# A change to a kernel

A Trainium2 kernel in raw Bass. Each change is traced through the code before it is run; then its result is given, and at the end why.

## The inputs

From the reference program:

~~~python
kernel_name = 'mk_cond_resid_d4_seqx_r4_b38c88'
~~~

The reference program's inputs, by name, type and shape:

~~~text
x: float32 [128, 64, 256]
cond_1024: float32 [128, 256]
itok_BxS_2_50255: int32 [128, 64]
L0_cond_W_z: float32 [256, 256]
L0_cond_U_z: float32 [256, 256]
L0_cond_C_z: float32 [256, 256]
L0_cond_b_z: float32 [256]
L0_cond_W_r: float32 [256, 256]
L0_cond_U_r: float32 [256, 256]
L0_cond_C_r: float32 [256, 256]
L0_cond_b_r: float32 [256]
L0_cond_W: float32 [256, 256]
L0_cond_U: float32 [256, 256]
L0_cond_C: float32 [256, 256]
L0_cond_b: float32 [256]
L1_cond_time_maa_k: float32 [256]
L1_cond_time_maa_r: float32 [256]
L1_cond_w_recept: float32 [256, 256]
L1_cond_w_key: float32 [16, 256, 512]
L1_cond_w_value: float32 [16, 512, 256]
L2_cond_W: float32 [256, 512]
L2_cond_b: float32 [256]
L2_cond_alpha: float32 [256]
L3_cond_Wx: float32 [256, 256]
L3_cond_Wh: float32 [256, 256]
L3_cond_b: float32 [256]
~~~

## The kernel

This version passes the check below. Parts that the changes do not touch are left out, as marked.

~~~python
import numpy as np
from contextlib import ExitStack
import concourse.bass as bass
import concourse.mybir as mybir
F32 = mybir.dt.float32
F32R = mybir.dt.float32r
I32 = mybir.dt.int32
ALU = mybir.AluOpType
ACT = mybir.ActivationFunctionType
AX = mybir.AxisListType
P = 128
B, T, D = 128, 64, 256
K = D // P
W = K * B
NP = T // 2
E, F = 16, 512
C = B * T // E
FT = F // P
ST = C // P
NSLOT = E * C
# ... lines 21 to 24 left out
U_R, U_Z, U_H, L2_H, L3_H = range(5)
S_R, S_Z, S_H, S_REC, S_L2, S_L3 = range(6)
# ... lines 27 to 34 stand in the diff
def exists(m, end=NP, start=0):
    return end > 2 if not isinstance(m, int) else start <= m < end
def build(nc, x, cond, ids, cmats, mats, smats, vecs, w_key, w_value, out, rows, yrows):
    with ExitStack() as ctx:
        scope = [ctx]
        def sb(name, shape, dt=F32):
            return scope[0].enter_context(nc.sbuf_tensor(name, shape, dt))
        def sem(name):
            return ctx.enter_context(nc.semaphore(name))
        bank = [ctx.enter_context(nc.psum_tensor(f"bank{i}", [P, 512], F32)) for i in range(8)]
        def pair_of(bk):
            return bk[:, :].rearrange("p (o s b) -> p o s b", o=K, s=2)
        xs = sb("xs", [P, (T + 1) * W])
        wm = sb("wm", [P, 5, K, D])
        wr = sb("wr", [P, 6, 2, K, D], F32R)
# ... lines 50 to 56 stand in the diff
        xrs = [sb("xrs", [P, 2, 2, K, B], F32R)]
        phases = ctx.enter_context(ExitStack())
        scope[0] = phases
        wkv = sb("wkv", [P, 2, 2, K * F])
        ein = sb("ein", [P, ST, D])
        with ExitStack() as phase:
# ... lines 63 to 68 stand in the diff
            carry = sb("carry", [P, E * T])
            count = sb("count", [P, E * T])
# ... lines 71 to 74 left out
            row_more = sb("row_more", [P, LATE - 4, D])
# ... lines 76 to 78 left out
        with ExitStack() as phase:
# ... lines 80 to 90 left out
            row = sb("row", [P, 4, D])
        with ExitStack() as phase:
# ... lines 93 to 97 left out
            yo = sb("yo", [P, 2, ST, D])
        phases.close()
        with ExitStack() as phase:
# ... lines 101 to 105 left out
            yrow = sb("yrow", [P, 4, D])
            x2s = sb("x2s", [P, 2, 2, K, B], F32R)
            x3s = sb("x3s", [P, 2, 2, K, B], F32R)
            h2 = sb("h2", [P, 2, W])
            h3 = sb("h3", [P, 4, W])
            leak = sb("leak", [P, K])
            g2 = sb("g2", [P, W])
# ... lines 113 to 116 left out
        um_in, wrest_in = sem("um_in"), sem("wrest_in")
        ws_in = [sem(f"ws_in_{g}") for g in "rzh"]
# ... lines 119 to 124 stand in the diff
        ws_hi, ws_lo = sem("ws_hi"), sem("ws_lo")
        x_hi, x_lo = sem("x_hi"), sem("x_lo")
# ... lines 127 to 129 left out
        seeded = [sem(f"seeded_{g}") for g in "rzh"]
        r_mm, z_mm, c_mm = sem("r_mm"), sem("z_mm"), sem("c_mm")
# ... lines 132 to 138 stand in the diff
        key_hi, value_hi, key_lo, value_lo = sem("key_hi"), sem("value_hi"), sem("key_lo"), sem("value_lo")
        einT_mm, ein_hi, ein_lo = sem("einT_mm"), sem("ein_hi"), sem("ein_lo")
        h_mm, rel_ready, sq_ready = sem("h_mm"), sem("rel_ready"), sem("sq_ready")
# ... lines 142 to 148 stand in the diff
        x2_ready, x2_hi, x2_lo = sem("x2_ready"), sem("x2_hi"), sem("x2_lo")
        x3_ready, x3_hi, x3_lo = sem("x3_ready"), sem("x3_hi"), sem("x3_lo")
# ... lines 151 to 159 stand in the diff
            if isinstance(n, int) and n < FIRST:
# ... lines 161 to 164 left out
        def at(t):
            return bass.ds(t * W + W, W)
        def pair(n, before=0):
            return bass.ds(n * 2 * W + (1 - before) * W, 2 * W)
        def half(k):
# ... lines 170 to 183 stand in the diff
                pair_c(2 * i, 0, i, True)
                pair_c(2 * i + 1, 1, i, True)
            for n in range(2 * full, 2 * full + 2):
                pair_c(n, n % 2, n // 2, True)
            with eng.Fori(full + 1, NP // 2 - 2) as i:
                pair_c(2 * i, 0, i, False)
                pair_c(2 * i + 1, 1, i, False)
            for n in range(NP - AHEAD, NP + 2):
                pair_c(n, n % 2, n // 2, True)
        block = ctx.enter_context(nc.Block())
        @block.sync
        def _(sp):
            sp.dma_start(xs[:, pair(0)], x[:, 0:2 * W]).then_inc(x0_in, 16)
            sp.dma_start(wsrc[:, S_Z, :, :], smats[:, S_Z, :, :]).then_inc(ws_in[S_Z], 16)
# ... lines 198 to 213 left out
            sp.dma_start(wm[:, L2_H:L3_H + 1, :, :], mats[:, L2_H:L3_H + 1, :, :]).then_inc(wrest_in, 16)
            def load_kv(e, u):
                sp.dma_start(wkv[:, u, 0, :], w_key[:, bass.ds(e * K * F, K * F)]).then_inc(kv_in[u], 16)
                sp.dma_start(wkv[:, u, 1, :], w_value[:, bass.ds(e * FT * D, FT * D)]).then_inc(kv_in[u], 16)
            def load_rows(e, u):
                sp.dma_start(ein[:, :, :],
                             rows[bass.ds(e * C, C), :].rearrange("(s p) d -> p s d", p=P)).then_inc(ein_in[u], 16)
            def store(e, u):
                sp.wait_ge(o_ready, (e + 1) * 2)
                sp.dma_start(yrows[bass.ds(e * C, C), :].rearrange("(s p) d -> p s d", p=P),
                             yo[:, u, :, :]).then_inc(y_out[u], 16)
            load_kv(0, 0)
            load_kv(1, 1)
# ... lines 227 to 232 stand in the diff
                for u in range(2):
                    sp.wait_ge(key_lo, 2 * n + u - 1)
                    sp.wait_ge(value_lo, 2 * n + u - 1)
                    load_kv(2 * n + u, u)
# ... lines 237 to 244 stand in the diff
                sp.dma_start(out[:, bass.ds(n * 2 * W, 2 * W)], xs[:, pair(n)]).then_inc(stored[q], 16)
            store_x3(0, 0, 0)
            store_x3(1, 1, 0)
            with sp.Fori(1, NP // 2 - 1) as i:
# ... lines 249 to 261 stand in the diff
            MISC, TR = bank[6], bank[7]
            def prod32(dst, w, rhs, start=False, ready=None):
                for k in range(K):
                    if ready:
                        pe.wait_ge(ready[0], ready[1] + k + 1)
                    for o in range(K):
                        mm = pe.matmul(dst(o), w[:, k, o * P:(o + 1) * P], rhs(k),
                                       start=start and o == 0 and k == 0, stop=k == K - 1, skip_group_check=True)
                return mm
            def receptance(n, p, bk, banks):
                pe.wait_ge(xr_lo, n + 1)
                wait_past(pe, rec_sig, n + 1 - banks)
                prod_split(bk, S_REC, split_of(xrs[p])).then_inc(rec_mm, 1)
            def prod_split(bk, m, rhs, first=0, last=6 * K, seeds=False):
                passes = [(o, k, a, b) for o in range(K) for k in range(K) for a, b in ((HI, HI), (HI, LO), (LO, HI))]
                for o, k, a, b in passes[first:last]:
                    mm = pe.matmul(pair_of(bk)[:, o, :, :], wr[:, m, a, k, o * P:(o + 1) * P], rhs(b, k),
                                   start=not seeds and (o, k, a, b) == (0, 0, HI, HI), stop=False, skip_group_check=True)
                return mm
            def step_of(bk, s):
                return lambda o: pair_of(bk)[:, o, s, :]
            def keep_warm(count, w, bk=5):
# ... lines 284 to 292 stand in the diff
                pe.wait_ge(cm_in[g], 16)
                prod32(lambda o: gates[g][1][:, half(o)], wc[:, g, :, :], lambda k: xs[:, half(k)], True)\
                    .then_inc(v_mm, 1)
            def count_before():
                pe.wait_ge(consts, 4)
                pe.wait_ge(total_ready, 1)
                pe.matmul(MISC[:, 0:E], lower[:, :], total[:, :], start=True, stop=True).then_inc(before_mm, 1)
            def turn_rows(t):
                pe.wait_ge(xk_ready, t + 1)
                wait_past(pe, row_ready, t)
                for k in range(K):
                    mm = pe.transpose(TR[:, k * P:(k + 1) * P], xk[:, half(k)], ident[:, :])
                mm.then_inc(tr_mm, 1)
# ... lines 306 to 313 left out
            def pair_a(n, q):
                xn = split_of(xsp[:, 1 - q, :, :, :, :])
                for s in range(2):
# ... lines 317 to 321 left out
                    for g, (m, done) in enumerate(((U_R, r_mm), (U_Z, z_mm), (U_H, c_mm))):
                        if s == 0 and isinstance(n, int) and n == 1:
                            pe.wait_ge(cond_in[g], 1)
# ... lines 325 to 332 stand in the diff
                            if more and s == 1:
                                project_x(1, n + 1, 1 - q, xn, 6, 10)
                        rhs = (lambda k: rg[:, k, :]) if g == 2 else (lambda k: h[:, s, half(k)])
# ... lines 336 to 362 left out
            TT, HB, OB = bank[0:2], bank[2:4], bank[4:8]
            def turn_in(e, u, n):
                pe.wait_ge(ein_in[u], (n + 1) * 16)
                wait_past(pe, ein_lo, e * K)
                for k in range(K):
                    for s in range(ST):
                        mm = pe.transpose(TT[k][:, s * P:(s + 1) * P], ein[:, s, k * P:(k + 1) * P], ident[:, :])
                    mm.then_inc(einT_mm, 1)
            def hidden(e, u):
                pe.wait_ge(key_lo, e + 1)
                for f in range(FT):
                    wait_past(pe, rel_ready, e * FT + f - 1)
                    for k in range(K):
                        if f == 0:
                            pe.wait_ge(ein_lo, e * K + k + 1)
                        for a, b in ((HI, HI), (HI, LO), (LO, HI)):
# ... lines 379 to 385 stand in the diff
                    pe.wait_ge(hid_lo, e * FT + f + 1)
                    for s in range(ST):
                        for a, b in ((HI, HI), (HI, LO), (LO, HI)):
                            mm = pe.matmul(OB[2 * u + s // 2][:, (s % 2) * D:(s % 2 + 1) * D],
# ... lines 390 to 402 stand in the diff
            pe.wait_ge(rec_sig, EARLY)
            experts(0)
            with pe.Fori(1, E // 2 - 1) as i:
                experts(i)
            experts(E // 2 - 1, last=True)
            G, Q, REC, Y = bank[0:2], bank[2:4], bank[4:6], bank[6:8]
            def turn_y(n, q, s, count):
                if s == 0:
                    wait_past(pe, ry_ready, n - 1)
                pe.wait_ge(gath[2 * q + s], count * 16)
                for k in range(K):
                    mm = pe.transpose(Y[q][:, s * W + k * B:s * W + (k + 1) * B],
# ... lines 415 to 421 stand in the diff
                prod_split(Q[q], S_L3, split_of(x3s)).then_inc(x3_used, 1)
            def step3(t, q, s):
# ... lines 424 to 435 stand in the diff
                if exists(n + 1):
                    proj2(n + 1, 1 - q)
# ... lines 438 to 447 left out
                if exists(n + 3) and not full:
                    turn_y(n + 3, 1 - q, 1, i + 2 + q)
                if ahead and exists(n + RA, start=RA):
                    receptance(n + RA, parity(q), REC[parity(q)], 2)
# ... lines 452 to 460 stand in the diff
            def own_wait():
                act.wait_ge(zeros_set, 1)
            act.dma_start(xs[:, 0:W], cond).then_inc(c_in, 16)
            for m in ORDER:
                act.dma_start(wc[:, m, :, :], cmats[:, m, :, :]).then_inc(cm_in[m], 16)
            act.wait_ge(zeros_set, 1)
            act.activation(warm[:, :], zeros[:, 0:1], ACT.Sigmoid).then_inc(warmed, 1)
            gates = [bank[0:2], bank[2:4], bank[4:6]]
            MISC, TR = bank[6], bank[7]
# ... lines 470 to 500 left out
            def high_xr(n, src, p, bufs):
                act.wait_ge(xr_ready, n + 1)
                wait_past(act, rec_mm, n + 1 - bufs)
                act.activation(xrs[p][:, HI, :, :, :].rearrange("p s k b -> p (s k b)"), xr[src][:, :], ACT.Copy)\
                   .then_inc(xr_hi, 1)
            def receptance(n, bk):
                own_wait()
                act.wait_ge(rec_mm, n + 1)
                act.activation(rr_of(n).rearrange("p (s k b) -> p k s b", s=2, k=K), pair_of(bk), ACT.Sigmoid)\
                   .then_inc(rec_sig, 1)
# ... lines 511 to 530 left out
            def pair_a(n, q, i):
# ... lines 532 to 565 left out
            def seed_first(g):
                act.wait_ge(v_mm, ORDER.index(g) + 1)
                conditioning(g, lambda k: pair_of(gates[g][0])[:, k, :, :]).then_inc(seeded[g], 1)
# ... lines 569 to 571 left out
            for g in ORDER:
                act.wait_ge(ws_in[g], 16)
                split_matrix(g)
                act.wait_ge(vec_in, 16)
                seed_first(g)
            for n in range(4):
                pair_a(n, n % 2, n // 2)
            with act.Fori(2, NP // 2 - 2) as i:
                pair_a(2 * i, 0, i)
                pair_a(2 * i + 1, 1, i)
            for n in range(NP - 4, NP):
                pair_a(n, n % 2, n // 2)
            receptance(1, MISC)
# ... lines 585 to 590 left out
            TT, HB, OB = bank[0:2], bank[2:4], bank[4:8]
# ... lines 592 to 600 left out
            def expert(e, u, sent, ahead, last=False):
                if not last:
                    high_value(e + 1, 1 - u, sent + u)
                for f in range(FT):
                    act.wait_ge(h_mm, e * FT + f + 1)
                    wait_past(act, sq_ready, e * FT + f - 1)
# ... lines 607 to 612 left out
                if isinstance(e, int) and e == 0:
                    high_xr(EARLY, 0, 0, 1)
                if ahead is not None:
                    high_key(e + 2, u, ahead)
# ... lines 617 to 625 stand in the diff
            expert(0, 0, 0, 1)
            expert(1, 1, 0, 1)
            with act.Fori(1, E // 2 - 1) as i:
                expert(2 * i, 0, i, i + 1)
                expert(2 * i + 1, 1, i, i + 1)
# ... lines 631 to 637 stand in the diff
            def flat(t, c):
                return t[:, c, :, :, :].rearrange("p s k b -> p (s k b)")
            def high_x2(n):
                own_wait()
                act.wait_ge(x2_ready, n + 1)
                wait_past(act, x2_used, n)
                act.activation(flat(x2s, HI), xs[:, pair(n)], ACT.Copy).then_inc(x2_hi, 1)
            def high_x3(n):
                own_wait()
# ... lines 647 to 656 stand in the diff
                    act.wait_ge(pre_ready, 2 * t + k + 1)
                    act.activation(h2[:, s, half(k)], pre[:, half(k)], ACT.Tanh).then_inc(h2_ready, 1)
            def state3(t, q, s, i):
                wait_past(act, summed[q], i * 16)
                act.wait_ge(p3_mm, t + 1)
                for k in range(K):
# ... lines 663 to 669 stand in the diff
                    gate2(2 * n, q, 0)
                if exists(n - 2):
                    state3(2 * n - 4, q, 0, i - 1)
# ... lines 673 to 680 left out
                if exists(n + 2):
                    high_x2(n + 2)
                if exists(n):
# ... lines 684 to 707 stand in the diff
            def running(part):
                ones = onehot[:, :, :].rearrange("p e t -> p (e t)")
                some = slice(part * E * T // 2, (part + 1) * E * T // 2)
                if part == 0:
                    dve.wait_ge(consts, 2)
                link(dve.tensor_tensor_scan(count[:, some], carry[:, some], ones[:, some], 0.0, ALU.mult, ALU.add))
                if part == 0:
                    return
                count3 = count[:, :].rearrange("p (e t) -> p e t", t=T)
                dve.tensor_copy(total[:, :], count3[:, :, T - 1:T].rearrange("p e t -> p (e t)"))\
                   .then_inc(total_ready, 1)
            def place(part):
# ... lines 720 to 736 left out
            def low(dst, src, high, done):
                dve.tensor_tensor(dst, src, high.bitcast(F32), ALU.subtract).then_inc(done, 1)
            def low_matrix(m):
                dve.wait_ge(ws_hi, m + 1 if m > 2 else ORDER.index(m) + 1)
                low(wr[:, m, LO, :, :], wsrc[:, m, :, :], wr[:, m, HI, :, :], ws_lo)
            def low_x(n, q):
# ... lines 743 to 754 stand in the diff
                dve.tensor_tensor(bk[:, :], bk[:, :], v2[:, g, :, :, :].rearrange("p k s b -> p (k s b)"),
                                  ALU.add).then_inc(cond_in[g], 1)
            def mix(t, u):
                dve.wait_ge(dx_ready, t + 1)
                wait_past(dve, tr_mm, t)
# ... lines 760 to 763 left out
            def low_key(e, u):
                dve.wait_ge(key_hi, e + 1)
                part = [wkr[:, u, c, :, :].rearrange("p a b -> p (a b)") for c in (HI, LO)]
                low(part[LO], wkv[:, u, 0, :], part[HI], key_lo)
            def low_value(e, u):
                dve.wait_ge(value_hi, e + 1)
                part = [wvr[:, u, c, :, :].rearrange("p a b -> p (a b)") for c in (HI, LO)]
                low(part[LO], wkv[:, u, 1, :], part[HI], value_lo)
            def mix_r(n, p, bufs):
                dve.wait_ge(dx2_ready, n + 1)
                wait_past(dve, xr_lo, n + 1 - bufs)
                xr3, dx3 = (v[p][:, :].rearrange("p (s k b) -> p s k b", s=2, k=K) for v in (xr, dx2))
                x3 = xs[:, pair(n)].rearrange("p (s k b) -> p s k b", s=2, k=K)
                for k in range(K):
                    a = dve.scalar_tensor_tensor(xr3[:, :, k, :], dx3[:, :, k, :], vec[:, V_MR, k:k + 1],
                                                 x3[:, :, k, :], ALU.mult, ALU.add)
                a.then_inc(xr_ready, 1)
            def deltas(n, p):
                dve.tensor_tensor(dx2[p][:, :], xs[:, pair(n, before=1)], xs[:, pair(n)], ALU.subtract)\
                   .then_inc(dx2_ready, 1)
            def low_xr(n, src, p):
                dve.wait_ge(xr_hi, n + 1)
# ... lines 786 to 793 stand in the diff
                    mix_r(0, 0, 1)
                if t == T - 4:
                    low_xr(0, 0, 0)
                if t == T - 3:
                    mix_r(1, 0, 1)
                if t == T - 2:
                    low_key(0, 0)
                    low_xr(1, 0, 0)
            def pair_a(n, q):
                for s in range(2):
                    t = 2 * n + s
                    hp, hn = h[:, s, :], h[:, 1 - s, :]
                    if isinstance(t, int) and t == 0:
                        dve.wait_ge(z_sig, 1)
                        dve.wait_ge(c_tanh, 1)
# ... lines 809 to 814 stand in the diff
                    for k in range(K):
                        dve.tensor_tensor(rg[:, k, :], rg[:, k, :], hp[:, half(k)], ALU.mult).then_inc(rh_ready, 1)
                    dve.wait_ge(z_sig, t + 1)
                    dve.scalar_tensor_tensor(wh[:, :], zg[:, :, :].rearrange("p k b -> p (k b)"), 1.0, hp,
                                             ALU.subtract, ALU.mult).then_inc(wh_ready, 1)
# ... lines 820 to 823 left out
                    dve.tensor_tensor(c, zg[:, :, :].rearrange("p k b -> p (k b)"), c, ALU.mult).then_inc(ph_ready, 1)
# ... lines 825 to 858 left out
            TT = bank[0:2]
# ... lines 860 to 893 left out
            expert(E - 1, 1, last=True)
# ... lines 895 to 905 stand in the diff
            dve.tensor_copy(h3[:, 3, :], xs[:, 0:W]).then_inc(h3_ready, 1)
            def flat(t, c):
                return t[:, c, :, :, :].rearrange("p s k b -> p (s k b)")
            def gate_y(n, q):
                dve.wait_ge(yT_mm, 2 * n + 2)
# ... lines 911 to 917 stand in the diff
                low(flat(x3s, LO), xs[:, pair(n)], flat(x3s, HI), x3_lo)
            def add_y(n):
                dve.wait_ge(ry_ready, n + 1)
                dve.tensor_tensor(xs[:, pair(n)], xs[:, pair(n)], rr_of(n), ALU.add).then_inc(x2_ready, 1)
            def inner(t, s):
                for k in range(K):
                    dve.wait_ge(g_sig, 2 * t + k + 1)
                    dve.tensor_tensor(gz[:, half(k)], g2[:, half(k)], xs[:, bass.ds(t * W + W + k * B, B)], ALU.mult)\
                       .then_inc(gz_ready, 1)
                dve.wait_ge(h2_ready, 2 * t + 2)
                for k in range(K):
                    dve.wait_ge(gz_ready, 2 * t + k + 1)
                    dve.scalar_tensor_tensor(pre[:, half(k)], h2[:, 1 - s, half(k)], leak[:, k:k + 1], gz[:, half(k)],
                                             ALU.mult, ALU.add).then_inc(pre_ready, 1)
            def add_h2(t, s):
# ... lines 933 to 938 stand in the diff
                    low_x3(n - 1)
                if exists(n + 2):
                    gate_y(n + 2, q)
# ... lines 942 to 951 left out
                if exists(n):
                    add_h2(2 * n + 1, 1)
                if ahead and exists(n + RA + 1, start=RA + 1):
# ... lines 955 to 965 stand in the diff
                pool.wait_ge(zeros_set, 1)
# ... lines 967 to 970 left out
            pool.memset(ident[:, :], 0.0).then_inc(const_step, 1)
# ... lines 972 to 977 left out
            pool.affine_select(ident[:, :], ident[:, :], pattern=[[-1, P]], compare_op=ALU.not_equal, fill=1.0,
                               base=0, channel_multiplier=1).then_inc(consts, 1)
# ... lines 980 to 1030 stand in the diff
                deltas(n, 0, 1)
            def gather(n, q, s, done):
# ... lines 1033 to 1052 stand in the diff
                if exists(n - 2, end=NP - 1):
                    add_h3(n - 2, q, i - 1)
# ... lines 1055 to 1062 stand in the diff
           L0_cond_U_r, L0_cond_C_r, L0_cond_b_r, L0_cond_W, L0_cond_U, L0_cond_C, L0_cond_b,
           L1_cond_time_maa_k, L1_cond_time_maa_r, L1_cond_w_recept, L1_cond_w_key, L1_cond_w_value,
# ... lines 1065 to 1071 left out
    smats = [L0_cond_W_r, L0_cond_W_z, L0_cond_W, a(L1_cond_w_recept).T, l2[D:], L3_cond_Wx]
# ... lines 1073 to 1089 left out
    rows = nc.dram_tensor("rows", (NSLOT, D), F32, kind="Internal").ap()
    yrows = nc.dram_tensor("yrows", (NSLOT + 1, D), F32, kind="Internal").ap()
# ... lines 1092 to 1095 left out
~~~

## The check

Each version is built for the chip and then run in the instruction-level simulator with its race detector on. The run must end, and the outputs must be finite and agree with the reference within bounds. A version can fail by a data race, a semaphore race, a deadlock, NaN or inf, wrong values, a read of memory that it has not written, or a refusal by the build. The simulator fills memory that was never written with NaN and refuses most reads of bytes that still belong to an earlier tile. The race detector takes semaphore waits and drains, with what follows from them, as order. Queue order serves between TensorE's matmuls and transposes, except in the row-tile case below; on another engine it does not order a compute instruction's write after an earlier compute instruction's read, whatever the distance. It also counts as data races, when nothing orders them, two engines on one PSUM bank and 32-partition quadrant, reads included; two matmuls from different row tiles of one tiling mode into one bank and quadrant; and two Pool instructions in which different Q7 cores both read or both write the same 16 partitions, the cores being counted from each operand's start partition. A wait on an engine's compute instruction covers its earlier compute instructions. Most reads of SBUF or PSUM bytes last written under another tensor's name are refused, padding included.

## Change 1, to the kernel above

~~~diff
--- before.py
+++ after.py
@@ -27,8 +27,9 @@
 HI, LO = 0, 1
 AHEAD = 4
 EARLY = 4
-RA = 10
-LATE = 6
+RA = 9
+SLOTS = 6
+LATE = 10
 def wait_past(eng, sem, count):
     if not isinstance(count, int) or count > 0:
         eng.wait_ge(sem, count)
@@ -50,7 +51,6 @@
         vec = sb("vec", [P, NVEC, K])
         ident = sb("ident", [P, P])
         slot_i = sb("slot_i", [P, T], I32)
-        idx = sb("idx", [P, 4], I32)
         rr = sb("rr", [P, EARLY, 2 * W])
         dx2 = [sb("dx2", [P, 2 * W])]
         xr = [sb("xr", [P, 2 * W])]
@@ -63,6 +63,7 @@
             scope[0] = phase
             wc = sb("wc", [P, 3, K, D])
             zeros = sb("zeros", [P, D])
+            zeros_r = sb("zeros_r", [P, D], F32R)
             warm = sb("warm", [P, 1])
             onehot = sb("onehot", [P, E, T])
             eidx = sb("eidx", [P, E, T])
@@ -119,6 +120,7 @@
         zfill, zeros_set = sem("zfill"), sem("zeros_set")
         consts, const_step, warmed = sem("consts"), sem("const_step"), sem("warmed")
         leak_ready = sem("leak_ready")
+        prime_set = sem("prime_set")
         route_step = sem("route_step")
         total_ready, before_mm, slots_ready = sem("total_ready"), sem("before_mm"), sem("slots_ready")
         v_mm, v_ready = sem("v_mm"), sem("v_ready")
@@ -132,7 +134,7 @@
         r_sig, z_sig, c_tanh = sem("r_sig"), sem("z_sig"), sem("c_tanh")
         rh_ready, wh_ready, ph_ready = sem("rh_ready"), sem("wh_ready"), sem("ph_ready")
         x1_ready, dx_ready, xk_ready = sem("x1_ready"), sem("dx_ready"), sem("xk_ready")
-        tr_mm, row_ready, idx_ready = sem("tr_mm"), sem("row_ready"), sem("idx_ready")
+        tr_mm, row_ready = sem("tr_mm"), sem("row_ready")
         scat = [sem(f"scat{i}") for i in range(4)]
         kv_in = [sem("kv_in0"), sem("kv_in1")]
         ein_in = [sem("ein_in0"), sem("ein_in1")]
@@ -142,7 +144,8 @@
         hid_hi, hid_lo = sem("hid_hi"), sem("hid_lo")
         o_mm, o_ready = sem("o_mm"), sem("o_ready")
         y_out = [sem("y_out0"), sem("y_out1")]
-        idy_ready = sem("idy_ready")
+        o_half, y_half, wz_in = sem("o_half"), sem("y_half"), sem("wz_in")
+        ry_first, x2_first = sem("ry_first"), sem("x2_first")
         gath = [sem(f"gath{i}") for i in range(4)]
         dx2_ready, xr_ready, xr_hi, xr_lo = sem("dx2_ready"), sem("xr_ready"), sem("xr_hi"), sem("xr_lo")
         rec_mm, rec_sig, yT_mm, ry_ready = sem("rec_mm"), sem("rec_sig"), sem("yT_mm"), sem("ry_ready")
@@ -151,9 +154,9 @@
         x2_used, x3_used = sem("x2_used"), sem("x3_used")
         h2_ready, h3_ready = sem("h2_ready"), sem("h3_ready")
         g_mm, g_sig, gz_ready, pre_ready = sem("g_mm"), sem("g_sig"), sem("gz_ready"), sem("pre_ready")
+        wx_in = sem("wx_in")
         p3_mm, out_ready, last_stored = sem("p3_mm"), sem("out_ready"), sem("last_stored")
         stored, summed = [sem("stored0"), sem("stored1")], [sem("summed0"), sem("summed1")]
-        pool_paced = sem("pool_paced")
         FIRST = 6
         ORDER = (1, 2, 0)
         def loads_of(n):
@@ -170,14 +173,16 @@
             return slice(k * B, (k + 1) * B)
         def split_of(tile):
             return lambda c, k: tile[:, c, :, k, :]
+        wz = wm[:, U_Z, :, :]
+        wx = wm[:, U_R, :, :]
         def parity(q):
             return (q + RA) % 2
         def rr_of(n):
             if isinstance(n, int) and n < EARLY:
                 return rr[:, n, :]
             return rr_on[:, bass.ds((n - EARLY) * 2 * W, 2 * W)]
-        def over_pairs(eng, pair_c):
-            for n in range(-AHEAD, 4):
+        def over_pairs(eng, pair_c, first=1):
+            for n in range(first, 4):
                 pair_c(n, n % 2, n // 2, True)
             full = (NP - RA - 1) // 2
             with eng.Fori(2, full) as i:
@@ -227,6 +232,8 @@
             for u in range(4):
                 sp.wait_ge(scat[u], 16 * (T // 4))
             load_rows(0, 0)
+            sp.dma_start(wx, smats[:, S_L3, :, :]).then_inc(wx_in, 16)
+            sp.dma_start(wz, smats[:, S_L2, :, :]).then_inc(wz_in, 16)
             sp.wait_ge(einT_mm, K)
             load_rows(1, 1)
             with sp.Fori(1, E // 2) as n:
@@ -237,8 +244,11 @@
                     sp.wait_ge(einT_mm, (2 * n + u) * K)
                     load_rows(2 * n + u, u)
                     store(2 * n + u - 2, u)
-            for e in range(E - 2, E):
-                store(e, e % 2)
+            store(E - 2, 0)
+            for j, landed in enumerate((y_half, y_out[1])):
+                sp.wait_ge(o_ready, E * 2 - 1 + j)
+                sp.dma_start(yrows[(2 * E - 2 + j) * C // 2:(2 * E - 1 + j) * C // 2, :].rearrange("(s p) d -> p s d", p=P),
+                             yo[:, 1, 2 * j:2 * j + 2, :]).then_inc(landed, 16)
             def store_x3(n, q, i):
                 wait_past(sp, stored[q], i * 16)
                 sp.wait_ge(x3_ready, 2 * n + 2)
@@ -249,13 +259,14 @@
                 store_x3(2 * i, 0, i)
                 store_x3(2 * i + 1, 1, i)
             store_x3(NP - 2, 0, NP // 2 - 1)
-            sp.wait_ge(out_ready, 1)
-            sp.dma_start(out[:, (NP - 1) * 2 * W:NP * 2 * W], xs[:, pair(NP - 1)]).then_inc(last_stored, 16)
+            for t in range(T - 2, T):
+                sp.wait_ge(out_ready, t - (T - 2) + 1)
+                sp.dma_start(out[:, t * W:(t + 1) * W], xs[:, at(t)]).then_inc(last_stored, 16)
             sp.wait_ge(summed[0], 16 * (NP // 2))
             sp.wait_ge(summed[1], 16 * (NP // 2 - 1))
             sp.wait_ge(stored[0], 16 * (NP // 2))
             sp.wait_ge(stored[1], 16 * (NP // 2 - 1))
-            sp.wait_ge(last_stored, 16)
+            sp.wait_ge(last_stored, 32)
         @block.tensor
         def _(pe):
             gates = [bank[0:2], bank[2:4], bank[4:6]]
@@ -284,9 +295,11 @@
                 for _ in range(count):
                     pe.matmul(bank[bk][:, 0:P], w[:, 0:P], w[:, 0:P], start=True, stop=True)
             pe.wait_ge(zeros_set, 1)
+            keep_warm(4, zeros)
+            pe.wait_ge(prime_set, 1)
             for g in ORDER:
                 for part in range(2):
-                    pe.matmul(gates[g][0][:, part * D:(part + 1) * D], zeros[:, 0:P], zeros[:, :],
+                    pe.matmul(gates[g][0][:, part * D:(part + 1) * D], zeros_r[:, 0:P], zeros_r[:, :],
                               start=part == 0, stop=True, skip_group_check=True)
             pe.wait_ge(c_in, 16)
             for g in ORDER:
@@ -325,8 +338,9 @@
                         if g == 2 and start:
                             pe.wait_ge(x_lo, 2)
                             project_x(0, 1, 1, xn).then_inc(proj_mm[0], 1)
-                            count_before()
                         elif g == 2:
+                            if isinstance(t, int) and t == 2:
+                                count_before()
                             if more and s == 0:
                                 pe.wait_ge(x_lo, n + 2)
                                 project_x(0, n + 1, 1 - q, xn, 0, 4)
@@ -379,7 +393,7 @@
                             mm = pe.matmul(HB[f % 2][:, :], wkr[:, u, a, k, f * P:(f + 1) * P], einr[:, b, k, :],
                                            start=k == 0 and (a, b) == (HI, HI), stop=k == K - 1 and a == LO)
                     mm.then_inc(h_mm, 1)
-            def project(e, u):
+            def project(e, u, last=False):
                 pe.wait_ge(value_lo, e + 1)
                 wait_past(pe, o_ready, (e - 1) * 2)
                 for f in range(FT):
@@ -390,13 +404,15 @@
                                            hidr[:, a, f, s * P:(s + 1) * P], wvr[:, u, b, f, :],
                                            start=f == 0 and s % 2 == 0 and (a, b) == (HI, HI),
                                            stop=f == FT - 1 and a == LO, skip_group_check=True)
+                        if last and f == FT - 1 and s == 1:
+                            mm.then_inc(o_half, 1)
                 mm.then_inc(o_mm, 1)
             def experts(i, last=False):
                 for u in range(2):
                     hidden(2 * i + u, u)
                     if not (last and u):
                         turn_in(2 * i + u + 1, 1 - u, i + u)
-                    project(2 * i + u, u)
+                    project(2 * i + u, u, last and u)
             for n in range(2, EARLY):
                 receptance(n, 0, MISC, 1)
             turn_in(0, 0, 0)
@@ -415,7 +431,7 @@
                                       yrow[:, 2 * q + s, k * P:(k + 1) * P], ident[:, :])
                 mm.then_inc(yT_mm, 1)
             def proj2(n, q):
-                pe.wait_ge(x2_lo, n + 1)
+                pe.wait_ge(x2_lo, n)
                 prod_split(G[q], S_L2, split_of(x2s)).then_inc(x2_used, 1)
             def proj3(n, q):
                 pe.wait_ge(x3_lo, n + 1)
@@ -424,12 +440,52 @@
                 pe.wait_ge(h3_ready, t + 1)
                 prod32(step_of(Q[q], s), wm[:, L3_H, :, :], lambda k: h3[:, (2 * q + s - 1) % 4, half(k)])\
                     .then_inc(p3_mm, 1)
-            def step2(t, q, s):
-                prod32(step_of(G[q], s), wm[:, L2_H, :, :], lambda k: h2[:, 1 - s, half(k)],
+            def step2(t, q, s, banks=G):
+                prod32(step_of(banks[q], s), wm[:, L2_H, :, :], lambda k: h2[:, 1 - s, half(k)],
                        ready=(h2_ready, 2 * t)).then_inc(g_mm, 1)
+            def single2(s):
+                pe.wait_ge((x2_first, x2_ready)[s], 1)
+                return prod32(step_of((G[0], Q[0])[s], s), wz,
+                              lambda k: xs[:, s * W + W + k * B:s * W + W + (k + 1) * B], start=True)
+            def first_pair():
+                receptance(EARLY + 2, 0, REC[0], 2)
+                pe.wait_ge(o_ready, E * 2)
+                turn_y(0, 0, 0, 1)
+                receptance(EARLY + 3, 1, REC[1], 2)
+                pe.wait_ge(wz_in, 16)
+                single2(0)
+                step2(0, 0, 0)
+                turn_y(0, 0, 1, 1)
+                single2(1).then_inc(x2_used, 1)
+                for s in range(2):
+                    turn_y(1, 1, s, 1)
+                receptance(EARLY + 4, 0, REC[0], 2)
+                step2(1, 0, 1, Q)
+                proj2(1, 1)
+                for n in (2, 3):
+                    for s in range(2):
+                        turn_y(n, n % 2, s, 2)
+                receptance(RA, 1, REC[1], 2)
+            def single3(t, q, s):
+                pe.wait_ge(x3_ready, t + 1)
+                prod32(step_of(Q[q], s), wx, lambda k: xs[:, t * W + W + k * B:t * W + W + (k + 1) * B], start=s == 0)
+            def last_pair(t, q):
+                step2(t, q, 0)
+                step3(t - 3, q, 1)
+                proj3(NP - 2, 1 - q)
+                step2(t + 1, q, 1)
+                step3(t - 2, 1 - q, 0)
+                pe.wait_ge(wx_in, 16)
+                single3(t, q, 0)
+                step3(t - 1, 1 - q, 1)
+                single3(t + 1, q, 1)
+                step3(t, q, 0)
+                step3(t + 1, q, 1)
             def pair_c(n, q, i, ahead):
-                if isinstance(n, int) and n in (-2, -1):
-                    keep_warm(3, ident, 0)
+                if isinstance(n, int) and n >= NP - 1:
+                    if n == NP - 1:
+                        last_pair(2 * n, q)
+                    return
                 full = ahead and exists(n + RA)
                 if exists(n):
                     step2(2 * n, q, 0)
@@ -452,9 +508,9 @@
                 if exists(n - 1):
                     step3(2 * n - 2, 1 - q, 0)
             pe.wait_ge(o_ready, (E - 1) * 2)
-            for n in range(EARLY, RA):
+            for n in range(EARLY, EARLY + 2):
                 receptance(n, n % 2, REC[n % 2], 2)
-            pe.wait_ge(o_ready, E * 2)
+            first_pair()
             over_pairs(pe, pair_c)
         @block.scalar
         def _(act):
@@ -617,9 +673,14 @@
                 if last:
                     act.wait_ge(value_lo, E)
                     high_xr(EARLY + 1, 0, 1, 2)
-                act.wait_ge(o_mm, e + 1)
+                if last:
+                    act.wait_ge(o_half, 1)
+                else:
+                    act.wait_ge(o_mm, e + 1)
                 wait_past(act, y_out[u], sent * 16)
                 for j in range(2):
+                    if last and j == 1:
+                        act.wait_ge(o_mm, E)
                     act.activation(yo[:, u, 2 * j:2 * j + 2, :].rearrange("p s d -> p (s d)"),
                                    OB[2 * u + j][:, :], ACT.Copy).then_inc(o_ready, 1)
             split_in(0)
@@ -631,7 +692,7 @@
             expert(E - 2, 0, E // 2 - 1, None)
             expert(E - 1, 1, E // 2 - 1, None, last=True)
             G, Q, REC = bank[0:2], bank[2:4], bank[4:6]
-            for n in range(EARLY, RA):
+            for n in range(EARLY, EARLY + 4):
                 receptance(n, REC[n % 2])
                 if n + 2 < RA:
                     high_xr(n + 2, 1 - n % 2, n % 2, 2)
@@ -647,10 +708,10 @@
                 act.wait_ge(x3_ready, 2 * n + 2)
                 wait_past(act, x3_used, n)
                 act.activation(flat(x3s, HI), xs[:, pair(n)], ACT.Copy).then_inc(x3_hi, 1)
-            def gate2(t, q, s):
+            def gate2(t, q, s, banks=G):
                 act.wait_ge(g_mm, t + 1)
                 for k in range(K):
-                    act.activation(g2[:, half(k)], pair_of(G[q])[:, k, s, :], ACT.Sigmoid,
+                    act.activation(g2[:, half(k)], pair_of(banks[q])[:, k, s, :], ACT.Sigmoid,
                                    bias=vec[:, V_B2, k:k + 1]).then_inc(g_sig, 1)
             def state2(t, s):
                 for k in range(K):
@@ -663,7 +724,24 @@
                     a = act.activation(h3[:, 2 * q + s, half(k)], pair_of(Q[q])[:, k, s, :], ACT.Tanh,
                                        bias=vec[:, V_B3, k:k + 1])
                 a.then_inc(h3_ready, 1)
+            def last_pair(n, q, i):
+                t = 2 * n
+                state3(t - 4, q, 0, i - 1)
+                high_x3(n - 1)
+                gate2(t, q, 0)
+                state2(t, 0)
+                state3(t - 3, q, 1, i - 1)
+                gate2(t + 1, q, 1)
+                state3(t - 2, 1 - q, 0, i)
+                state2(t + 1, 1)
+                state3(t - 1, 1 - q, 1, i)
+                state3(t, q, 0, i)
+                state3(t + 1, q, 1, i)
             def pair_c(n, q, i, ahead):
+                if isinstance(n, int) and n >= NP - 1:
+                    if n == NP - 1:
+                        last_pair(n, q, i)
+                    return
                 if exists(n - 1):
                     high_x3(n - 1)
                 if exists(n):
@@ -684,24 +762,35 @@
                     state2(2 * n + 1, 1)
                 if ahead and exists(n + RA, start=RA):
                     receptance(n + RA, REC[parity(q)])
+            gate2(0, 0, 0)
+            state2(0, 0)
+            receptance(EARLY + 4, REC[0])
+            high_x2(1)
+            high_xr(RA, 0, 1, 2)
+            gate2(1, 0, 1, Q)
+            state2(1, 1)
+            high_x2(2)
+            receptance(RA, REC[1])
             over_pairs(act, pair_c)
         @block.vector
         def _(dve):
             gates = [bank[0:2], bank[2:4], bank[4:6]]
             MISC = bank[6]
             dve.memset(zeros[:, :], 0.0).then_inc(zeros_set, 1)
+            dve.memset(zeros_r[:, :], 0.0).then_inc(prime_set, 1)
             dve.memset(h[:, 0, :], 0.0).then_inc(h_ready, K)
             chain = [0]
             def link(ins):
                 chain[0] += 1
                 ins.then_inc(route_step, 1)
                 dve.wait_ge(route_step, chain[0])
-            def route():
+            def route_ids():
                 dve.wait_ge(id_in, 16)
                 link(dve.tensor_single_scalar(id_i[:, :], id_i[:, :], E - 1, ALU.bitwise_and))
                 link(dve.tensor_single_scalar(id_i[:, :], id_i[:, :], float(HASH), ALU.mult))
                 link(dve.tensor_single_scalar(id_i[:, :], id_i[:, :], E - 1, ALU.bitwise_and))
                 link(dve.tensor_copy(ef[:, :], id_i[:, :]))
+            def route_ones():
                 dve.wait_ge(consts, 1)
                 link(dve.tensor_tensor(onehot[:, :, :], eidx[:, :, :],
                                        ef[:, :].unsqueeze(1).broadcast_to([P, E, T]), ALU.is_equal))
@@ -743,12 +832,12 @@
                 dve.wait_ge(x_hi, n + 1)
                 f = [xsp[:, q, c, :, :, :].rearrange("p s k b -> p (s k b)") for c in (HI, LO)]
                 low(f[LO], xs[:, pair(n)], f[HI], x_lo)
-            route()
             low_x(0, 0)
-            for i, g in enumerate(ORDER):
-                low_matrix(g)
-                if i < 2:
-                    running(i)
+            low_matrix(ORDER[0])
+            route_ids()
+            low_matrix(ORDER[1])
+            route_ones()
+            low_matrix(ORDER[2])
             def add_cond(g, n, q):
                 dve.wait_ge(proj_mm[g], n + 1)
                 bk = gates[g][q]
@@ -786,8 +875,10 @@
                 f = [xrs[p][:, c, :, :, :].rearrange("p s k b -> p (s k b)") for c in (HI, LO)]
                 low(f[LO], xr[src][:, :], f[HI], xr_lo)
             def spare(t):
-                if 2 <= t < 6:
-                    place(t - 2)
+                if t < 2:
+                    running(t)
+                if 3 <= t < 7:
+                    place(t - 3)
                 if T - 8 <= t < T - 5:
                     low_matrix(3 + t - (T - 8))
                 if t == T - 5:
@@ -809,6 +900,7 @@
                         for k in range(K):
                             dve.tensor_tensor(hn[:, half(k)], zg[:, k, :], hh[:, k, :], ALU.mult).then_inc(h_ready, 1)
                         low_x(1, 1)
+                        spare(0)
                         continue
                     dve.wait_ge(h_ready, 2 * t + 2)
                     dve.wait_ge(r_sig, t)
@@ -895,11 +987,12 @@
             Y = bank[6:8]
             dve.wait_ge(key_lo, E)
             dve.wait_ge(value_lo, E)
-            for n in range(EARLY + 1, RA):
+            for n in range(EARLY + 1, EARLY + 3):
                 deltas(n + 1, n % 2)
                 low_xr(n, (n + 1) % 2, n % 2)
                 mix_r(n + 1, n % 2, 2)
             dve.wait_ge(y_out[0], 16 * (E // 2))
+            dve.wait_ge(y_half, 16)
             dve.wait_ge(y_out[1], 16 * (E // 2))
             dve.tensor_scalar(leak[:, :], vec[:, V_AL, :], -1.0, 1.0, ALU.mult, ALU.add).then_inc(leak_ready, 1)
             dve.tensor_copy(h2[:, 1, :], xs[:, 0:W]).then_inc(h2_ready, K)
@@ -911,7 +1004,7 @@
                 dve.wait_ge(rec_sig, n + 1)
                 dve.tensor_tensor(rr_of(n), Y[q][:, :], rr_of(n), ALU.mult).then_inc(ry_ready, 1)
             def low_x2(n):
-                dve.wait_ge(x2_hi, n + 1)
+                dve.wait_ge(x2_hi, n)
                 low(flat(x2s, LO), xs[:, pair(n)], flat(x2s, HI), x2_lo)
             def low_x3(n):
                 dve.wait_ge(x3_hi, n + 1)
@@ -933,6 +1026,13 @@
                 dve.wait_ge(h2_ready, 2 * t + 4)
                 dve.tensor_tensor(xs[:, at(t)], xs[:, at(t)], h2[:, s, :], ALU.add).then_inc(x3_ready, 1)
             def pair_c(n, q, i, ahead):
+                if isinstance(n, int) and n >= NP - 1:
+                    if n == NP - 1:
+                        low_x3(n - 1)
+                        for s in range(2):
+                            inner(2 * n + s, s)
+                            add_h2(2 * n + s, s)
+                    return
                 if exists(n):
                     inner(2 * n, 0)
                 if exists(n - 1):
@@ -955,11 +1055,42 @@
                     deltas(n + RA + 1, parity(q))
                 if ahead and exists(n + RA + 1, start=RA + 1):
                     mix_r(n + RA + 1, parity(q), 2)
+            def first_y(s):
+                part = slice(s * W, (s + 1) * W)
+                dve.wait_ge(yT_mm, s + 1)
+                dve.wait_ge(rec_sig, 1)
+                dve.tensor_tensor(rr_of(0)[:, part], Y[0][:, part], rr_of(0)[:, part], ALU.mult)\
+                    .then_inc((ry_first, ry_ready)[s], 1)
+                dve.wait_ge((ry_first, ry_ready)[s], 1)
+                dve.tensor_tensor(xs[:, at(s)], xs[:, at(s)], rr_of(0)[:, part], ALU.add)\
+                    .then_inc((x2_first, x2_ready)[s], 1)
+            def ahead_xr(n):
+                deltas(n + 1, n % 2)
+                mix_r(n + 1, n % 2, 2)
+            n = EARLY + 3
+            deltas(n + 1, n % 2)
+            low_xr(n, (n + 1) % 2, n % 2)
+            mix_r(n + 1, n % 2, 2)
+            for s in range(2):
+                first_y(s)
+            low_xr(EARLY + 4, 1, 0)
+            ahead_xr(RA - 1)
+            inner(0, 0)
+            gate_y(1, 1)
+            add_y(1)
+            add_h2(0, 0)
+            low_x2(1)
+            inner(1, 1)
+            gate_y(2, 0)
+            add_y(2)
+            add_h2(1, 1)
+            low_xr(RA, 0, 1)
+            low_x2(2)
+            ahead_xr(RA)
             over_pairs(dve, pair_c)
-            n = NP - 1
-            dve.wait_ge(h3_ready, T + 1)
-            dve.tensor_tensor(xs[:, pair(n)], xs[:, pair(n)], h3[:, 2:4, :].rearrange("p s w -> p (s w)"),
-                              ALU.add).then_inc(out_ready, 1)
+            for t in range(T - 2, T):
+                dve.wait_ge(h3_ready, t + 2)
+                dve.tensor_tensor(xs[:, at(t)], xs[:, at(t)], h3[:, 2 + t % 2, :], ALU.add).then_inc(out_ready, 1)
         @block.gpsimd
         def _(pool):
             def own_wait():
@@ -980,51 +1111,39 @@
             last_slot, zero_row = pool.to_reg(NSLOT - 1), pool.to_reg(NSLOT)
             def step_a(t, u):
                 pool.wait_ge(h_ready, 2 * t + 4)
-                pool.sem_inc(pool_paced, 1)
                 pool.tensor_tensor(xs[:, at(t)], xs[:, at(t)], h[:, 1 - u, :], ALU.add).then_inc(x1_ready, 1)
                 pool.wait_ge(x1_ready, t + 1)
                 wait_past(pool, xk_ready, t - 1)
-                pool.sem_inc(pool_paced, 1)
                 pool.tensor_tensor(dx[:, u, :], xs[:, at(t - 1)], xs[:, at(t)], ALU.subtract).then_inc(dx_ready, 1)
             def scatter(t, u, sent):
                 wait_past(pool, scat[u], sent * 16)
-                pool.tensor_copy(idx[:, u:u + 1], slot_i[:, bass.ds(t, 1)]).then_inc(idx_ready, 1)
-                pool.wait_ge(idx_ready, t + 1)
                 pool.wait_ge(row_ready, t + 1)
-                pool.sem_inc(pool_paced, 1)
-                src = row_more[:, t - 4, :] if isinstance(t, int) and 4 <= t < LATE else row[:, u, :]
-                pool.indirect_dma_start(rows, bass.IndirectOffsetOnAxis(idx[:, u:u + 1], axis=0), src, None,
+                pool.indirect_dma_start(rows, bass.IndirectOffsetOnAxis(slot_i[:, t:t + 1], axis=0), row_more[:, t - 4, :] if 4 <= t < LATE else row[:, u, :], None,
                                         bounds_check=last_slot, oob_is_err=False).then_inc(scat[u], 16)
             def deltas(n, p, bufs):
                 wait_past(pool, xr_ready, n + 1 - bufs)
                 own_wait()
                 pool.tensor_tensor(dx2[p][:, :], xs[:, pair(n, before=1)], xs[:, pair(n)], ALU.subtract)\
                     .then_inc(dx2_ready, 1)
+            sent = [0]
             def pair_a(n, q, i):
                 for s in range(2):
                     t = 2 * n + s
                     if exists(t, end=T - 1):
                         step_a(t, s)
-                    if isinstance(t, int) and t < LATE:
-                        continue
-                    if isinstance(t, int) and t == LATE:
+                    if t == SLOTS + 1:
                         pool.wait_ge(slots_ready, 1)
                         pool.wait_ge(zfill, 16 * (ZPARTS + 1))
-                        for e in range(LATE - 1):
-                            scatter(e, e % 4, e // 4)
-                    scatter(t - 1, (2 * q + s - 1) % 4, i - 1 if q == s == 0 else i)
+                    while t > SLOTS and sent[0] < min(t, 2 * (t - SLOTS)):
+                        scatter(sent[0], sent[0] % 4, sent[0] // 4)
+                        sent[0] += 1
                     if isinstance(t, int) and t == T - 8:
                         deltas(0, 0, 1)
                     if isinstance(t, int) and t == T - 4:
                         deltas(1, 0, 1)
                     if isinstance(t, int) and t == T - 2:
                         deltas(2, 0, 1)
-            for n in range(4):
-                pair_a(n, n % 2, n // 2)
-            with pool.Fori(2, NP // 2 - 2) as i:
-                pair_a(2 * i, 0, i)
-                pair_a(2 * i + 1, 1, i)
-            for n in range(NP - 4, NP):
+            for n in range(NP):
                 pair_a(n, n % 2, n // 2)
             scatter(T - 1, 3, T // 4 - 1)
             for n in range(3, EARLY + 2):
@@ -1033,20 +1152,17 @@
                 t, u = 2 * n + s, 2 * q + s
                 wait_past(pool, gath[u], done * 16)
                 wait_past(pool, yT_mm, t - 3)
-                pool.tensor_copy(idx[:, u:u + 1], slot_i[:, bass.ds(t, 1)]).then_inc(idy_ready, 1)
-                pool.wait_ge(idy_ready, t + 1)
-                pool.sem_inc(pool_paced, 1)
-                pool.indirect_dma_start(yrow[:, u, :], None, yrows, bass.IndirectOffsetOnAxis(idx[:, u:u + 1], axis=0),
+                pool.indirect_dma_start(yrow[:, u, :], None, yrows,
+                                        bass.IndirectOffsetOnAxis(slot_i[:, t:t + 1], axis=0),
                                         bounds_check=zero_row, oob_is_err=False).then_inc(gath[u], 16)
             def add_h3(n, q, i):
                 pool.wait_ge(h3_ready, 2 * n + 3)
                 pool.wait_ge(stored[q], (i + 1) * 16)
                 wait_past(pool, summed[q], i * 16)
-                pool.sem_inc(pool_paced, 1)
                 pool.dma_start(out[:, bass.ds(n * 2 * W, 2 * W)],
                                h3[:, 2 * q:2 * q + 2, :].rearrange("p s w -> p (s w)"),
                                accum_op=ALU.add).then_inc(summed[q], 16)
-            def pair_c(n, q, i, ahead):
+            def pair_c(n, q, i):
                 if exists(n + 4):
                     for s in range(2):
                         gather(n + 4, q, s, i + 2)
@@ -1055,8 +1171,10 @@
             pool.wait_ge(value_lo, E)
             pool.wait_ge(key_lo, E)
             pool.wait_ge(y_out[0], 16 * (E // 2))
+            pool.wait_ge(y_half, 16)
             pool.wait_ge(y_out[1], 16 * (E // 2))
-            over_pairs(pool, pair_c)
+            for n in range(-AHEAD, NP + 2):
+                pair_c(n, n % 2, n // 2)
 def _halves(a):
     return a.reshape(K, P, -1).transpose(1, 0, 2)
 def kernel(x, cond_1024, itok_BxS_2_50255, L0_cond_W_z, L0_cond_U_z, L0_cond_C_z, L0_cond_b_z, L0_cond_W_r,
~~~

### Trace

1. Hunks in diff order.
 - Constants: `RA` 10→9, new `SLOTS = 6`, `LATE` 6→10. `row_more` is `[P, LATE - 4, D]`, so it grows from 2 to 6 rows.
 - Buffers: `idx` goes, `zeros_r` (F32R, 1 KiB) is added.
 - Semaphores: `prime_set`, `o_half`, `y_half`, `wz_in`, `wx_in`, `ry_first`, `x2_first` are added; `idx_ready`, `idy_ready`, `pool_paced` go.
 - `wz`/`wx` alias `wm[:, U_Z]` and `wm[:, U_R]`; `over_pairs` starts at 1.
 - SP: loads `wx`, `wz`; the last expert is stored in halves; the last pair is stored by step.
 - PE: priming uses `zeros_r`; `count_before` moves; `o_half`, `first_pair`, `last_pair`, `single2` and `single3` are added.
 - ACT: `o_half`, `last_pair`, a prologue for pair 0.
 - DVE: routing is reordered, `spare` is shifted, `first_y` and a prologue are added, and the last add is split.
 - Pool: loops are fully unrolled, the scatter schedule is new, and offsets come straight from `slot_i`.

2. Priming. `dve.memset(zeros_r...)` increments `prime_set`, and PE waits for 1 before the matmuls. Both operands are F32R and the output is an fp32 bank. `keep_warm(4, zeros)` writes bank 5 with `start=True`; `prod32(..., True)` later starts bank 5 afresh on the same queue. This closes.

3. Weight reuse. Is `wx` or `wz` loaded over weights still in use? SP first waits `scat[u]` ≥ 16·16 = 256 on all four, so row 63 has been scattered. That row follows `h` of step 63, hence the last U_R and U_Z matmuls. Readers wait `wx_in` and `wz_in`. Closed by `sp.wait_ge(scat[u], 16 * (T // 4))`.

4. Last expert halves. `o_half` is incremented at s=1 of the last f, once OB[2] is finished; ACT copies j=0, then waits `o_mm` ≥ E for j=1. SP waits `o_ready` ≥ 31, then 32, and stores rows (30+j)·256 onward from `yo[:, 1, 2j:2j+2]`. `y_half` and `y_out[1]` each get 16; `y_out[1]` still totals 8·16 = 128. DVE and Pool wait on both. Closed.

5. Pair 0. `single2(0)` starts bank 0 (G[0]) and `single2(1)` starts bank 2 (Q[0]), each followed by `step2` into the same half. `x2_used` becomes 1 at `single2(1)`, so `high_x2(1)` waiting 1 is consistent. `x2_hi` now begins at pair 1, which matches `dve.wait_ge(x2_hi, n)` and `pe.wait_ge(x2_lo, n)`. `first_y` splits by step: `ry_ready` and `x2_ready` each still receive one count for pair 0. Closed.

6. Last pair. With NP = 32, n = 31, t = 62, q = 1: `step3(59, 1, 1)` finishes pair 29, `proj3(30, 0)` starts Q[0], and `single3(62, 1, 0)` starts Q[1] after `x3_ready` ≥ 63. ACT read pair 29 out of Q[1] in `state3(59, 1, 1)`, which stands before `state2(63)` but after `state2(62)`. `single3(62)` needs only `x3_ready` 63. PE's `step3(60)` needs `h3_ready` ≥ 61, which covers step 59's tanh, and it stands before `single3`. Closed.

7. Pool scatter order. At t = 7: while sent < min(7, 2), rows 0 and 1. At t = 8: rows 2, 3. t = 9: 4, 5. t = 10: 6, 7. t = 11: 8, 9. t = 12: 10, 11. t = 13: 12, then one per step up to 62 at t = 63, and `scatter(T - 1, 3, T // 4 - 1)` sends 63. Each row is sent once. Semaphore counts e//4 agree.

8. Offsets. `slot_i[:, t:t+1]` is I32, SBUF, one per partition. It is complete before use by `pool.wait_ge(slots_ready, 1)`. `place` now runs at t = 3..6 and needs `before_mm`, which `count_before` issues at t = 2 after `running(0)` and `running(1)`. No cycle shows, since `total_ready` comes from DVE's t = 1.

9. Source of the scatter: `row_more[:, t - 4, :] if 4 <= t < LATE else row[:, u, :]`. For t = 4..9 Pool reads row_more[0..5]. Who writes row_more[4] and [5], rows 8 and 9? PE transposes into `TR` (bank 7) and then depends on `row_ready`. DVE names no `TR` for this phase, while ACT sets `MISC, TR = bank[6], bank[7]`; Pool and DMA cannot read PSUM. The evacuation therefore appears to be ACT's. Its exact line is left out.

10. ACT's loop is printed and unchanged: `for n in range(4): pair_a(n, ...)`, then `with act.Fori(2, NP // 2 - 2) as i: pair_a(2 * i, 0, i)`. The first integer iterations cover t = 0..7; from t = 8 to 55 the index is a register. Row t needs h of step t, so rows 8 and 9 cannot be copied before those register iterations. One loop body has one destination form for all its pairs, which must be the four-slot `row`. Rows 8 and 9 thus go to row[0] and row[1].

11. In the old code the readers agreed: `isinstance(t, int) and 4 <= t < LATE` with LATE = 6 covered rows 4 and 5, which fall in the integer part. Pool is now unrolled and its test reaches 9, with nothing printed extending the writer's unrolled part. At Pool t = 11, `scatter(8, ...)` passes `row_ready` ≥ 9 and reads row_more[4], whose bytes were never written under that name.

12. Could a stall come first? A looped copy into `row` must wait for an earlier scatter of its slot. Row 8 into row[0] would wait `scat[0]` for rows 0 and 4; row 4 is sent at Pool t = 9, after `pool.wait_ge(h_ready, 22)`, hence after ACT's tanh of step 9. A copy placed before that tanh would close a cycle. The position of the copy and its wait are left out, so this stays possible, not shown.

13. Tail of Pool: `gather` and `add_h3` use integer n in range(-4, 34) with `exists` bounds, and the counts are unchanged. Closed.

14. Weighing. The prologue, epilogue and half stores hold. The mismatch of row_more between the unrolled Pool reader and ACT's code, unrolled only to t = 7 before its loop, does not close. The forecast is a read of unwritten row_more bytes at row 8 or sooner. A deadlock over slot reuse is the runner-up; a pass would require the unseen copy to be made by something other than that loop.

Verdict before the run: it reads memory that it has not written, or goes out of bounds (chance of passing: 24 in 100).

### Result

The version was refused by the build.

~~~text
AssertionError: memset: ap has dtype dt.float32r, which MEMSET cannot write (the compiler back end fails NEFF generation with NCC_IXCG864, an ISA check); memset a float32 bitcast of the access pattern instead, ap.bitcast(dt.float32), which fills it with the constant's float32 bits (a float32r matmul truncates the low 12 mantissa bits of whatever the tile holds)
  line 1210, in kernel: build(nc, *args, out, rows, yrows)
  line 775, in build: @block.vector
  line 780, in _: dve.memset(zeros_r[:, :], 0.0).then_inc(prime_set, 1)
~~~

## Trying a fix

The build refuses `dve.memset(zeros_r[:, :], 0.0)`: the operand has dtype float32r, which MEMSET cannot write. Change 1 added `zeros_r` with dtype `F32R` and this memset to fill it. Step 2 of the trace checked the matmul dtypes and the wait on `prime_set`, but not the dtype that the fill writes. The neighbouring memset of `zeros` is float32 and passes that line. A repair can fill the same bytes through a float32 view while PE still reads them as float32r. Zero has the same all-clear bit pattern in both, so truncation changes nothing. The bitcast belongs on the memset destination: making the tensor `F32` would undo the float32r priming that the change wants. The two `h` and `zeros` memsets printed beside it, and the Pool memset of `ident`, have float32 operands and need no repair.

~~~diff
--- before.py
+++ after.py
@@ -778,5 +778,5 @@
             MISC = bank[6]
             dve.memset(zeros[:, :], 0.0).then_inc(zeros_set, 1)
-            dve.memset(zeros_r[:, :], 0.0).then_inc(prime_set, 1)
+            dve.memset(zeros_r[:, :].bitcast(F32), 0.0).then_inc(prime_set, 1)
             dve.memset(h[:, 0, :], 0.0).then_inc(h_ready, K)
             chain = [0]
~~~

The view keeps tensor, address and byte count, so the dtype refusal should go and `prime_set` still orders the fill before the priming matmuls. `high.bitcast(F32)` already uses the same call on an access pattern. No space or count changes. The larger risk is a fault hidden so far: Pool reads rows 8 and 9 from `row_more`, while the writer is left out, and the new scatter schedule may close a cycle or meet unwritten bytes. Chance of passing: 40 in 100.

The patched version read memory that it had not written, or went out of bounds.

~~~text
RuntimeError: Attempt to read data for sbuf tensor row_more (id: 34) accessed memory that's uninitialized
~~~

### A second try, on top of the first

The first fault is gone: the `zeros_r` refusal no longer shows, and a fault that it hid does. The message names `row_more` and no row. Pool, fully unrolled by change 1, reads `row_more[:, t - 4, :]` for t = 4..9, since `LATE` went from 6 to 10. The copy out of `TR` is left out. It is likely ACT's, as only PE and ACT name `TR`, and likely picks `row_more` for integer t alone. ACT's `range(4)` gives integers for t = 0..7, then `Fori(2, ...)` starts at t = 8, so rows 8 and 9 likely land in `row`. A repair has to keep writer and reader on one buffer. Lowering `LATE` would send rows back to `row` slots that the delayed scatters still hold; two more unrolled ACT pairs cover t = 8..11, even for a copy one step late.

~~~diff
--- before.py
+++ after.py
@@ -631,7 +631,7 @@
                 act.wait_ge(vec_in, 16)
                 seed_first(g)
-            for n in range(4):
+            for n in range(6):
                 pair_a(n, n % 2, n // 2)
-            with act.Fori(2, NP // 2 - 2) as i:
+            with act.Fori(3, NP // 2 - 2) as i:
                 pair_a(2 * i, 0, i)
                 pair_a(2 * i + 1, 1, i)
~~~

Pairs 4 and 5 become integers and the loop takes pairs 6 to 27, so each pair still runs once with the same `i`. Rows 8 and 9 should then be written in `row_more`. Row 10 reuses `row[2]` once row 6 is sent, at Pool t = 10, likely before ACT needs it. The risks are a left-out copy made elsewhere, an integer test in ACT's hidden lines, and a later fault in the new prologue or epilogue. Chance of passing: 60 in 100.

The patched version passed the check.

The run confirms both patches together: the memset through a float32 view is accepted, and rows 8 and 9 are read where they were written. The patched version was not run on a chip. It cures both faults and keeps the change whole, at the price of two more unrolled ACT pairs. The second cause and the forecast's reuse of `row[2]` guess at left-out lines.

"Lowering `LATE` would send rows back to `row` slots that the delayed scatters still hold" is too broad. It holds for rows 6 and 7, whose slots keep rows 2 and 3 until Pool's t = 8. With `LATE = 8`, rows 8 and 9 would take the slots of rows 0 and 1, which are issued at t = 7. If the left-out copy waits for rows 0 and 4 on `scat[0]`, as step 12 supposes, it still waits for row 4, sent at Pool t = 9, and may close a cycle; whether `LATE = 8` would mend the fault is not shown.

## Why change 1 failed

The deciding rule comes from the build's message: a memset may not write an access pattern whose dtype is float32r. It is raised while the body is traced, before any semaphore or memory access is checked. Before the change no such tile was primed: the priming matmuls read `zeros`, which takes the default dtype F32.

The second run showed a second fault. Its rule is that most reads of bytes that nothing has written are refused, this scatter's read of its source among them, so the writer and the reader of a row must choose the same tile for it. Before the change `LATE = 6` kept the rows of `row_more` to 4 and 5, inside the steps 0 to 7 that ACT traces with integers. The change raised the bound and unrolled Pool, but not ACT. That the copy is ACT's and tests for an integer step rests on left-out lines; the passing run, with nothing but ACT's unrolling added, bears it out.

The trace in hindsight. Step 2 went wrong. It quoted `dve.memset(zeros_r...)`, checked the semaphore and the matmul operands, and ended "This closes", without asking whether a memset may write F32R. Step 14 repeated it with "The prologue ... hold".

The printed code gave a hint: the other memsets whose tiles are declared in the printed lines, of `zeros` and `ident`, write F32 tiles, while the F32R tiles `xrs` and `wr` are filled by an `ACT.Copy` activation or by the `tensor_tensor` in `low`. That pattern does not state the rule, but it marks the one new pairing of instruction and dtype.

Steps 9 to 11 found the second fault, which the build refusal hid and which the second run then showed. The deadlock that step 12 left open did not come first. In the patched version ACT's integer steps reach 11, which covers rows 8 and 9. The counts in steps 4 and 7 hold.

To carry over. When a change adds a tile of dtype float32r, check that each instruction that fills it may write that dtype: by this message a memset may not, while the patched version fills it through a float32 bitcast of the access pattern.
